# Causal linear attention, then a top-4 mixture of experts with shared expert

A Trainium2 kernel in raw Bass, and a series of changes to it. Each change is traced through the code, then its result is given.

The kernel normalises token tiles of 128 rows, applies causal linear attention with a running state, and then runs a top-4 mixture of 32 experts plus a shared expert. Each engine has its own instruction stream, and `pipelined` drives matching steps on all of them: over `NT` token tiles, over `NJ` expert tiles, and over the groups and rows of the last phase. In a step, `tile_of(skew)` names the tile that is `skew` steps behind, so one step works on several tiles at different stages. Many SBUF buffers rotate by `a.b` or `a.ring`, while the PSUM tensors `pT0`, `pT1`, `pQV`, `pO` and `pS` are shared between stages. Only semaphore counts order the engines; `wait` drops counts of zero or less, and `wait_at_ends` issues a wait only in the peeled first and last steps.

## The inputs

The reference program's inputs, by name, type and shape:

~~~text
L0_attn_X: float32 [2, 2048, 256]
L0_attn_Wq: float32 [256, 256]
L0_attn_Wv: float32 [256, 256]
L0_attn_q_norm_w: float32 [16, 16]
L0_attn_v_norm_w: float32 [16, 16]
L0_ffn_Wg: float32 [256, 32]
L0_ffn_W1: float32 [32, 256, 128]
L0_ffn_W2: float32 [32, 128, 256]
L0_ffn_W3: float32 [32, 256, 128]
L0_ffn_Ws1: float32 [256, 256]
L0_ffn_Ws2: float32 [256, 256]
L0_ffn_Ws3: float32 [256, 256]
~~~

## The kernel

This version passes the check below. Parts that the changes do not touch are left out, as marked.

~~~python
from contextlib import ExitStack
import concourse.bass as bass
from concourse import mybir
F32 = mybir.dt.float32
BF16 = mybir.dt.bfloat16
I32 = mybir.dt.int32
U32 = mybir.dt.uint32
ALU = mybir.AluOpType
ACT = mybir.ActivationFunctionType
AX_X = mybir.AxisListType.X
P = 128
LN_EPS = 1e-5
RMS_EPS = 1e-8
TOP_K = 4
CAP_FACTOR = 4
class Tile:
    def __init__(self, t, ring, turn=None):
        self.t, self.ring = t, ring
        self.b = ring % 2
        self.turn = turn
def pipelined(eng, n, unroll, lead, depth, step, before_loop=None):
    def peeled(i):
        def tile_of(skew):
            return Tile(i - skew, (i - skew) % 4, i // unroll) if 0 <= i - skew < n else None
        step(tile_of)
    def looped(r, k):
        def tile_of(skew):
            return Tile(r * unroll + (k - skew), (k - skew) % unroll if unroll == 4 else (k - skew) % 2, r)
        step(tile_of)
# ... lines 30 to 39 left out
def wait(eng, sem, count, most=None):
    if isinstance(count, int):
        if count <= 0:
            return
        if most is not None:
            count = min(count, most)
    eng.wait_ge(sem, count)
def wait_at_ends(eng, sem, count, most=None):
    if isinstance(count, int):
        wait(eng, sem, count, most)
def build(nc, X, Wq, Wv, q_norm_w, v_norm_w, Wg, W1, W2, W3, Ws1, Ws2, Ws3, out):
    B, L, D = X.shape
    H, d = q_norm_w.shape
    E = Wg.shape[1]
    F = W1.shape[2]
    FS = Ws1.shape[1]
    T = B * L
    NT = T // P
    NTB = L // P
    KC = D // P
    FC = FS // P
    PAIRS = T * TOP_K
    CAP = CAP_FACTOR * PAIRS // E
    NBE = T // P
    NB = E * NBE
    NJ = PAIRS // P + E
    HG = P // d
    NP_ = H // 2
    TG = 512
    NG = T // TG
    assert D == 256 and d == 16 and F == 128 and FS == 256 and E == 32
    ctx = ExitStack()
    with ctx:
        def sb(name, shape, dt=F32):
            return ctx.enter_context(nc.sbuf_tensor(name, shape, dt))
        def pb(name):
            return ctx.enter_context(nc.psum_tensor(name, [P, 512], F32))
        def sem(name):
            return ctx.enter_context(nc.semaphore(name))
        xn2_rows = nc.dram_tensor("xn2_rows", [T, D], F32).ap()
        lists = nc.dram_tensor("lists", [(NB + 1) * P, 1], F32).ap()
        y_rows = nc.dram_tensor("y_rows", [NJ * P, D], F32).ap()
# ... lines 82 to 150 left out
        def part(width):
            cut[0] += width
            assert cut[0] <= E * D
            return arena[:, cut[0] - width:cut[0]]
# ... lines 155 to 166 left out
        A_END = cut[0]
# ... lines 168 to 220 left out
        S = {n: sem(n) for n in names}
# ... lines 222 to 229 left out
        POOL_CONSTS = 27
        def settled(eng, sem, count):
            wait(eng, sem, count)
            if not isinstance(count, int):
                eng.sem_inc(passed[eng.engine], 1)
        block = ctx.enter_context(nc.Block())
        @block.sync
        def _(sp):
# ... lines 238 to 255 left out
            def step(tile_of):
                if (a := tile_of(3)) is not None:
                    wait(sp, S["xn2_done"], a.t + 1)
                    sp.dma_start(xn2_rows.rearrange("(t p) c -> t p c", p=P)[bass.ds(a.t, 1)].rearrange("a p c -> (a p) c"),
                                 xn2[:, a.b, :]).then_inc(stored[a.b], 16)
            pipelined(sp, NT, 2, lead_a, 5, step)
            sp.wait_ge(S["o_ps"], NT)
            sp.wait_ge(S["ot_ps"], NT)
            sp.wait_ge(S["logits_ps"], NT)
# ... lines 265 to 267 left out
            def store_step(tile_of):
                if (a := tile_of(7)) is not None:
                    wait(sp, S["y_done"], a.t + 1)
                    sp.dma_start(y_rows.rearrange("(t p) c -> t p c", p=P)[bass.ds(a.t, 1)].rearrange("a p c -> (a p) c"),
                                 y[:, a.ring, :]).then_inc(put[a.ring], 16)
            pipelined(sp, NJ, 4, 8, 8, store_step)
            def out_step(tile_of):
                if (a := tile_of(0)) is not None:
                    wait(sp, S["summed"], a.t + 1)
                    sp.dma_start(out_tiles[bass.ds(a.t, 1)].rearrange("a p c -> (a p) c"),
                                 xall[:, bass.ds(a.t, 1), :].rearrange("p a c -> p (a c)")).then_inc(final[a.b], 16)
# ... lines 279 to 282 left out
        def _(pool):
            def pool_wait(sem, count, most=None):
                settled(pool, sem, count)
            pool.memset(pad, float(PAIRS)).then_inc(S["consts_pool"], 1)
            c = [1]
            def chain(ins):
                c[0] += 1
                ins.then_inc(S["consts_pool"], 1)
                pool.wait_ge(S["consts_pool"], c[0])
# ... lines 292 to 324 left out
            def scatter(a, k):
                pool.indirect_dma_start(out=lists, out_offset=bass.IndirectOffsetOnAxis(ap=posi[:, a.b, k:k + 1], axis=0),
                                        in_=pid[:, a.b, k:k + 1], in_offset=None).then_inc(scattered[a.b], 16)
            def step(tile_of):
                if (a := tile_of(0)) is not None:
                    pool_wait(S["mean1"], a.t + 1)
                    pool_wait(S["xn_done"], a.t - 1)
                    pool.tensor_scalar(var1[:], mv1[:, a.b, 1:2], LN_EPS, None, ALU.add).then_inc(S["var1_done"], 1)
                    pool_wait(S["var1_done"], a.t + 1)
                    pool.tensor_tensor(rs1[:, a.b:a.b + 1], var1[:], minus_half[:], ALU.pow
                                       ).then_inc(S["rstd1"], 1)
                if (a := tile_of(6)) is not None:
                    pool_wait(scattered[a.b], (a.t - a.b) * 32, None)
                    pool.tensor_copy(pid[:, a.b, :], pair_all[:, bass.ds(a.t, 1), :].rearrange("p a k -> p (a k)")
                                     ).then_inc(S["pid_done"], 1)
                    pool_wait(S["pid_done"], a.t + 1)
                    pool_wait(S["pos_done"], a.t + 1)
                    scatter(a, 0)
                    scatter(a, 1)
                if (a := tile_of(4)) is not None:
                    pool_wait(S["mean2"], a.t + 1)
                    pool_wait(S["xn2_done"], a.t - 1)
                    pool.tensor_scalar(var2[:], mv2[:, a.b, 1:2], LN_EPS, None, ALU.add).then_inc(S["var2_done"], 1)
                    pool_wait(S["var2_done"], a.t + 1)
                    pool.tensor_tensor(rs2[:, a.b:a.b + 1], var2[:], minus_half[:], ALU.pow
                                       ).then_inc(S["rstd2"], 1)
                if (a := tile_of(1)) is not None:
                    pool_wait(S["guess_done"], a.t + 1)
                    pool_wait(S["v_done"], a.t - 1)
                    pool.tensor_scalar(msq[:], ss[:, a.b, :], RMS_EPS, None, ALU.add).then_inc(S["msq_done"], 1)
                    pool.tensor_tensor(gg[:], guess[:], guess[:], ALU.mult).then_inc(S["gg_done"], 1)
                    pool_wait(S["msq_done"], a.t + 1)
                    pool_wait(S["gg_done"], a.t + 1)
                    pool.tensor_tensor(mgg[:], msq[:], gg[:], ALU.mult).then_inc(S["mgg_done"], 1)
                    pool_wait(S["mgg_done"], a.t + 1)
                    pool.tensor_scalar(fac[:], mgg[:], -0.5, 1.5, ALU.mult, ALU.add).then_inc(S["fac_done"], 1)
                    pool_wait(S["fac_done"], a.t + 1)
                    pool.tensor_tensor(rr[:, a.b, :], guess[:], fac[:], ALU.mult).then_inc(S["rms_done"], 1)
                if (a := tile_of(6)) is not None:
                    scatter(a, 2)
                    scatter(a, 3)
                if (a := tile_of(2)) is not None:
                    for j in range(2):
                        pool_wait(S["s_copied"], 2 * a.t + j + 1)
                        v = s_sb[:, j].rearrange("p g r l -> p (g r) l")
                        pool.affine_select(out=v, in_=v, compare_op=ALU.is_ge, fill=0.0, base=0,
                                           pattern=[[0, 4], [1, P]], channel_multiplier=-1).then_inc(S["masked_pool"], 1)
# ... lines 372 to 380 left out
            def expert_step(tile_of):
                if (a := tile_of(1)) is not None:
                    pool_wait(S["xT_ps"], a.t - 3)
                    pool_wait(S["bcopy"], a.t + 1)
                    pool.indirect_dma_start(out=xg[:, a.ring, :], out_offset=None, in_=xn2_rows,
                                            in_offset=bass.IndirectOffsetOnAxis(ap=tok_b[:, a.ring:a.ring + 1], axis=0)
                                            ).then_inc(gathered[a.ring], 16)
            pipelined(pool, NJ, 4, 8, 8, expert_step)
            for b in range(4):
                pool.wait_ge(put[b], 16 * NJ // 4)
            pool.wait_ge(S["hb_ps"], NJ)
            def rows_step(tile_of):
                if (a := tile_of(0)) is not None:
                    pool_wait(S["summed"], a.t - 3)
                    pool_wait(S["rcopy"], a.t + 1)
                    for k in range(TOP_K):
                        pool.indirect_dma_start(out=rows[:, a.ring, k, :], out_offset=None, in_=y_rows,
                                                in_offset=bass.IndirectOffsetOnAxis(ap=row_b[:, a.ring, k:k + 1], axis=0)
                                                ).then_inc(rows_in[a.ring], 16)
            pipelined(pool, NT, 4, 4, 0, rows_step)
        @block.scalar
        def _(act):
            for k in range(KC):
                act.wait_ge(S["wt_ps"], k + 1)
                act.copy(wqv[:, k, :], (pT0, pT1)[k][:]).then_inc(S["wt_done"], 1)
            def step(tile_of):
                if (a := tile_of(5)) is not None:
                    wait(act, S["nmx_done"], a.t + 1)
                    wait(act, S["prob_done"], a.t - 1)
                    act.activation(ex[:, a.b, :], lg[:, a.b, :], ACT.Exp, bias=nmx[:, a.b:a.b + 1], scale=1.0,
                                   accum_out=se[:, a.b:a.b + 1]).then_inc(S["exp_done"], 1)
                if (a := tile_of(1)) is not None:
                    wait(act, S["qv_ps"], a.t + 1)
                    wait(act, S["ss_done"], a.t)
                    act.activation(sq, pQV[:], ACT.Square, scale=float(d) ** -0.5).then_inc(S["sq_done"], 1)
                if (a := tile_of(2)) is not None:
                    wait(act, S["qT_ps"], a.t + 1)
                    wait(act, S["scores_ps"], 4 * a.t)
                    for r in range(2):
                        for g in range(KC):
                            last = act.activation(qm[:, r, g, :], pT1[:, g * P:(g + 1) * P], ACT.Copy,
                                                  scale=mwq[:, r, g:g + 1])
                    last.then_inc(S["qm_done"], 1)
                if (a := tile_of(1)) is not None:
                    wait(act, S["ss_done"], a.t + 1)
                    act.activation(lnm[:], ss[:, a.b, :], ACT.Ln, bias=eps_col[:]).then_inc(S["ln_done"], 1)
                    wait(act, S["ln_done"], a.t + 1)
                    wait(act, S["rms_done"], a.t)
                    act.activation(guess[:], lnm[:], ACT.Exp, scale=-0.5).then_inc(S["guess_done"], 1)
                if (a := tile_of(3)) is not None:
                    wait(act, S["o_ps"], a.t + 1)
                    wait(act, S["ot_ps"], a.t - 1)
                    for g in range(KC):
                        last = act.activation(oT[:, a.b, g, :], pO[:, g * P:(g + 1) * P], ACT.Copy, scale=wvc[:, g:g + 1])
                    last.then_inc(S["oT_done"], 1)
                if (a := tile_of(2)) is not None:
                    wait(act, S["o_ps"], a.t)
                    act.copy(qT, pT1[:, 0:D].rearrange("p (g m) -> p g m", g=KC)).then_inc(S["qT_done"], 1)
                if (a := tile_of(4)) is not None:
                    wait(act, S["x2T_ps"], a.t + 1)
                    wait(act, S["logits_ps"], a.t - 1)
                    src = pT0[:, 0:D].rearrange("p (g m) -> p g m", g=KC)
                    act.copy(x2T[:, a.b], src)
                    act.copy(x2T_all[:].rearrange("p k (t l) -> p k t l", l=P)[:, :, bass.ds(a.t, 1), :].rearrange("p k a l -> p k (a l)"),
                             src).then_inc(S["x2T_done"], 1)
                if (a := tile_of(2)) is not None:
                    for j in range(2):
                        wait(act, S["scores_ps"], 4 * a.t + j + 1)
                        wait(act, S["o_ps"], a.t)
                        act.copy(s_sb[:, j].rearrange("p g r l -> p (g r l)"), pS[j][:]).then_inc(S["s_copied"], 1)
                if (a := tile_of(0)) is not None:
                    wait(act, S["xnT_ps"], a.t + 1)
                    wait(act, S["qv_ps"], a.t - 1)
                    wait(act, S["scores_ps"], 4 * (a.t - 1))
                    act.copy(xnT[:, a.b], pT0[:, 0:D].rearrange("p (g m) -> p g m", g=KC)).then_inc(S["xnT_done"], 1)
                if (a := tile_of(5)) is not None:
                    wait(act, S["rank_ps"], a.t + 1)
                    wait(act, S["placed_done"], a.t)
                    act.copy(rk[:], pT1[:, 0:E]).then_inc(S["rk_done"], 1)
                if (a := tile_of(4)) is not None:
                    wait(act, S["logits_ps"], a.t + 1)
                    wait(act, S["nmx_done"], a.t - 1)
                    wait(act, S["exp_done"], a.t - 1)
                    act.copy(lg[:, a.b, :], pO[:, 0:E]).then_inc(S["lg_done"], 1)
            act.wait_ge(S["wc_in"], 64)
            act.wait_ge(S["consts_pool"], POOL_CONSTS)
            act.wait_ge(S["consts_dve"], 8)
            act.preload_act_table_set("natural_log_exp_and_others")
            pipelined(act, NT, 2, lead_a, 6, step)
            act.preload_act_table(ACT.Silu)
            def expert_step(tile_of):
                if (a := tile_of(4)) is not None:
                    wait(act, S["xT_ps"], a.t + 1)
                    wait(act, S["hb_ps"], a.t - 1)
                    act.copy(xgT[:, a.b], pT0[:, 0:D].rearrange("p (g m) -> p g m", g=KC)).then_inc(S["xT_done"], 1)
                if (a := tile_of(5)) is not None:
                    wait(act, S["hb_ps"], a.t + 1)
                    wait(act, S["ge_done"], a.t - 1)
                    act.activation(sge[:, a.b, :], pS[a.b][:, 0:F], ACT.Silu).then_inc(S["sge_done"], 1)
                if (a := tile_of(7)) is not None:
                    wait(act, S["y_ps"], a.t + 1)
                    wait(act, put[a.ring], (a.t - a.ring) * 4)
                    act.copy(y[:, a.ring, :], pS[2 + a.b][:, 0:D]).then_inc(S["y_done"], 1)
            pipelined(act, NJ, 4, 8, 8, expert_step)
            for b in range(4):
                act.wait_ge(put[b], 16 * NJ // 4)
            def shared_step(tile_of):
                if (a := tile_of(0)) is not None:
                    for m in range(FC):
                        wait(act, S["h_ps"], FC * a.t + m + 1)
                        wait(act, S["gsh_done"], FC * (a.t - 1) + m + 1)
                        act.activation(sg[:, m, :], pS[2 * m][:], ACT.Silu).then_inc(S["silu_done"], 1)
            pipelined(act, NG, 2, 2, 1, shared_step)
        @block.tensor
        def _(pe):
            pe.wait_ge(S["w_in"], 32)
            pe.wait_ge(S["consts_pool"], POOL_CONSTS)
            for k in range(KC):
                for n, w in enumerate((wq_in, wv_in)):
                    for o in range(KC):
                        at = n * D + o * P
                        last = pe.transpose((pT0, pT1)[k][:, at:at + P], w[:, o, k * P:(k + 1) * P], ident[:])
                last.then_inc(S["wt_ps"], 1)
            pe.wait_ge(S["wt_done"], KC)
            pe.wait_ge(S["consts_dve"], 5)
            pe.wait_ge(S["wg_in"], 16)
            def step(tile_of):
                if (a := tile_of(1)) is not None:
                    wait(pe, S["xnT_done"], a.t + 1)
                    wait(pe, S["v_done"], a.t)
                    for k in range(KC):
                        last = pe.matmul(pQV[:], xnT[:, a.b, k, :], wqv[:, k, :], start=(k == 0), stop=(k == KC - 1))
                    last.then_inc(S["qv_ps"], 1)
                if (a := tile_of(4)) is not None:
# ... lines 515 to 517 left out
                    for g in range(KC):
                        last = pe.transpose(pS[3][:, g * P:(g + 1) * P], oT[:, a.b, g, :], ident[:])
                    last.then_inc(S["ot_ps"], 1)
                if (a := tile_of(2)) is not None:
# ... lines 522 to 524 left out
                    for g in range(KC):
                        last = pe.transpose(pT1[:, g * P:(g + 1) * P], qn[:, a.b, g * P:(g + 1) * P], ident[:])
                    last.then_inc(S["qT_ps"], 1)
                if (a := tile_of(3)) is not None:
# ... lines 529 to 534 left out
                    for g in range(KC):
                        pe.matmul(pO[:, g * P:(g + 1) * P], w_bd[:, a.b, g * P:(g + 1) * P], qT[:, g, :],
                                  start=(g == 0), stop=False, skip_group_check=True)
                    for g in range(KC):
                        for r in range(2):
                            for j in range(4):
                                last = pe.matmul(pO[32 * j:32 * j + 32, g * P:(g + 1) * P],
                                                 vp[:, a.b, 4 * g + j, r:r + 2, :], s_sb[:, j, g, r, :],
                                                 start=False, stop=(r == 1), skip_group_check=True)
                    last.then_inc(S["o_ps"], 1)
                if (a := tile_of(2)) is not None:
                    wait(pe, S["v_done"], a.t + 1)
                    wait_at_ends(pe, S["raw_done"], a.t)
                    wait_at_ends(pe, S["x2T_done"], a.t - 2)
                    for g in range(KC):
                        last = pe.matmul(pT0[:, g * P:(g + 1) * P], xn[:, a.b, g * P:(g + 1) * P],
                                         vp[:, a.b, 4 * g:4 * g + 4, 0:3:2, :], start=True, stop=True)
                    last.then_inc(S["state_ps"], 1)
                    wait(pe, S["qm_done"], a.t + 1)
                    wait(pe, S["x2_done"], a.t - 1)
                    wait_at_ends(pe, S["masked"], 2 * a.t)
                    wait_at_ends(pe, S["s_copied"], 2 * a.t)
                for g, j in ((g, j) for g in range(KC) for j in range(4)):
                    if (a := tile_of(2)) is not None:
                        last = pe.matmul(pS[j][:, g * 256:(g + 1) * 256], xnT[32 * j:32 * j + 32, a.b, g, :],
                                         qm[32 * j:32 * j + 32, :, g, :], start=(g == 0), stop=True,
                                         skip_group_check=True)
                        if g == KC - 1:
                            last.then_inc(S["scores_ps"], 1)
                    if (g, j) == (KC - 1, 1) and (a := tile_of(4)) is not None:
                        wait(pe, S["xn2_done"], a.t + 1)
                        wait(pe, S["raw_done"], a.t + 3, NT)
                        wait_at_ends(pe, S["x2T_done"], a.t)
                        for c in range(KC):
                            last = pe.transpose(pT0[:, c * P:(c + 1) * P], xn2[:, a.b, c * P:(c + 1) * P], ident[:])
                        last.then_inc(S["x2T_ps"], 1)
                if (a := tile_of(5)) is not None:
                    wait(pe, S["mask_done"], a.t + 1)
                    wait(pe, S["mcum_done"], a.t)
                    wait(pe, S["qT_done"], a.t + 4, NT)
                    wait_at_ends(pe, S["rk_done"], a.t)
                    pe.matmul(pT1[:, 0:E], tri_bf[:], mask[:, a.b, :], start=True, stop=False)
                    pe.matmul(pT1[:, 0:E], ones_bf[:], mcum[:, a.b, :], start=False, stop=True).then_inc(S["rank_ps"], 1)
                if (a := tile_of(0)) is not None:
                    wait(pe, S["xn_done"], a.t + 1)
                    wait(pe, S["x2T_done"], a.t - 3)
                    wait_at_ends(pe, S["raw_done"], a.t - 1)
                    for g in range(KC):
                        last = pe.transpose(pT0[:, g * P:(g + 1) * P], xn[:, a.b, g * P:(g + 1) * P], ident[:])
                    last.then_inc(S["xnT_ps"], 1)
                if (a := tile_of(4)) is not None:
# ... lines 586 to 593 left out
            pe.wait_ge(S["rk_done"], NT)
            pe.matmul(pT1[:, 0:E], ones_bf[:], mcum[:, NT % 2, :], start=True, stop=True).then_inc(S["cnt_ps"], 1)
            pe.wait_ge(S["tab_blk"], 1)
            for n in range(2):
                last = pe.matmul(pT1[0:1, n * P:(n + 1) * P], ejc[:, n:n + 1], ident[:], start=True, stop=True)
            last.then_inc(S["erow_ps"], 1)
            pe.wait_ge(S["tab_lj_in"], 32)
            pe.transpose(pT0[:, 0:P], lj[:, 0, :], ident[:])
            pe.transpose(pT0[:, P:NJ], lj[0:NJ - P, 1, :], ident[0:NJ - P, 0:NJ - P]).then_inc(S["tab_ps"], 1)
            pe.wait_ge(S["tab_done"], 1)
            pe.wait_ge(S["erow_done"], 1)
            pe.wait_ge(S["w13_in"], 16 * 2 * KC)
            pe.wait_ge(S["w2_in"], 16)
            pe.wait_ge(S["masked"], 2 * NT)
            number = [pe.alloc_register(f"expert{n}") for n in range(4)]
            def load_number(a):
                pe.reg_load(number[a.ring], erow[0:1, bass.ds(a.t, 1)])
            def expert_of(a):
                return nc.s_assert_within(pe.snap(number[a.ring]), 0, E - 1, skip_runtime_bounds_check_because="the table holds experts 0 .. E-1 only")
            def expert_step(tile_of):
                if (a := tile_of(4)) is not None:
                    wait(pe, gathered[a.ring], (a.t - a.ring) * 4 + 16)
                    wait(pe, S["xT_done"], a.t)
                    for g in range(KC):
                        last = pe.transpose(pT0[:, g * P:(g + 1) * P], xg[:, a.ring, g * P:(g + 1) * P], ident[:])
                    last.then_inc(S["xT_ps"], 1)
                if (a := tile_of(5)) is not None:
                    e = expert_of(a)
                    wait(pe, S["xT_done"], a.t + 1)
                    wait(pe, S["ge_done"], a.t - 1)
                    for k in range(KC):
                        last = pe.matmul(pS[a.b][:, 0:2 * F], xgT[:, a.b, k, :],
                                         w13[:, bass.ds(e, 1), k, :, :].rearrange("p a n f -> p (a n f)"),
                                         start=(k == 0), stop=(k == KC - 1))
                    last.then_inc(S["hb_ps"], 1)
                if (a := tile_of(4)) is not None:
                    load_number(a)
                if (a := tile_of(6)) is not None:
                    wait(pe, S["ge_done"], a.t + 1)
                    wait(pe, S["gT_done"], a.t)
                    pe.transpose(pT1[:, 0:P], ge[:, a.b, :], ident[:]).then_inc(S["gT_ps"], 1)
                if (a := tile_of(7)) is not None:
                    e = expert_of(a)
                    wait(pe, S["gT_done"], a.t + 1)
                    wait(pe, S["y_done"], a.t - 1)
                    pe.matmul(pS[2 + a.b][:, 0:D], geT[:, a.b, :],
                              w2[:, bass.ds(e, 1), :].rearrange("p a c -> p (a c)"), start=True, stop=True
                              ).then_inc(S["y_ps"], 1)
            pipelined(pe, NJ, 4, 8, 8, expert_step)
            pe.wait_ge(S["y_done"], NJ)
            pe.wait_ge(S["ws_in"], 48)
            def shared_step(tile_of):
                if (a := tile_of(0)) is not None:
                    for m in range(FC):
                        wait(pe, S["gsh_done"], FC * (a.t - 1) + m + 1)
                        for n in range(2):
                            for k in range(KC):
                                last = pe.matmul(pS[2 * m + n][:], ws13[:, k, n, m * P:(m + 1) * P],
                                                 x2T_all[:, k, bass.ds(a.t * TG, TG)], start=(k == 0), stop=(k == KC - 1))
                        last.then_inc(S["h_ps"], 1)
# ... lines 654 to 663 left out
        def _(dve):
# ... lines 665 to 667 left out
            def chain(ins):
                c[0] += 1
                ins.then_inc(S["consts_dve"], 1)
                dve.wait_ge(S["consts_dve"], c[0])
            chain(dve.tensor_scalar(par_i[:], par_i[:], 4, 1, ALU.logical_shift_right, ALU.bitwise_and))
            chain(dve.tensor_copy(par_f[:, 1:2], par_i[:]))
            chain(dve.tensor_scalar(par_f[:, 0:1], par_f[:, 1:2], -1.0, 1.0, ALU.mult, ALU.add))
            chain(dve.tensor_copy(eidx[:], eidx_i[:]))
            chain(dve.tensor_copy(pair_all[:].rearrange("p t k -> p (t k)"), pair_i[:]))
# ... lines 677 to 682 left out
            def x_tile(a):
                return xall[:, bass.ds(a.t, 1), :].rearrange("p a c -> p (a c)")
            def step(tile_of):
                a0, a1, a2, a4, a5, a6 = (tile_of(s) for s in (0, 1, 2, 4, 5, 6))
                if a0 is not None:
                    dve.bn_stats(st[:], x_tile(a0)).then_inc(S["stats1"], 1)
                if a6 is not None:
                    wait(dve, S["rk_done"], a6.t + 1)
                    dve.tensor_tensor(place[:], rk[:], ebase[:], ALU.add).then_inc(S["placed_done"], 1)
                if a5 is not None:
                    settled(dve, S["lg_done"], a5.t + 1)
# ... lines 694 to 702 left out
                    wait(dve, S["max_done"], a5.t + 1)
                    wait(dve, S["exp_done"], a5.t - 1)
                    dve.tensor_scalar(nmx[:, a5.b:a5.b + 1], m8[:, 0:1], -1.0, None, ALU.mult).then_inc(S["nmx_done"], 1)
                if a6 is not None:
                    wait(dve, S["place_done"], a6.t + 1)
                    dve.tensor_reduce(pos[:], ohr[:], AX_X, ALU.add).then_inc(S["pos_kept"], 1)
                if a6 is not None:
                    wait(dve, S["pos_kept"], a6.t + 1)
                    wait(dve, scattered[a6.b], (a6.t - a6.b) * 32)
                    dve.tensor_copy(posi[:, a6.b, :], pos[:]).then_inc(S["pos_done"], 1)
                    dve.tensor_copy(posi_all[:, bass.ds(a6.t, 1), :].rearrange("p a k -> p (a k)"), pos[:])
                if a5 is not None:
                    t1 = a5.t + 1
                    wait(dve, S["exp_done"], t1)
                    dve.reciprocal(rin[:], se[:, a5.b:a5.b + 1]).then_inc(S["rin_done"], 1)
                if a4 is not None:
                    wait(dve, S["ot_ps"], a4.t + 1)
                    dve.tensor_tensor(x_tile(a4), x_tile(a4), pS[3][:, 0:D], ALU.add).then_inc(S["x2_done"], 1)
                if a5 is not None:
                    wait(dve, S["rin_done"], t1)
                    dve.tensor_scalar(prob[:], ex[:, a5.b, :], rin[:], None, ALU.mult).then_inc(S["prob_done"], 1)
                if a4 is not None:
                    settled(dve, S["x2_done"], a4.t + 1)
                    dve.bn_stats(st2[:], x_tile(a4)).then_inc(S["stats2"], 1)
                if a1 is not None:
                    wait(dve, S["sq_done"], a1.t + 1)
                    wait(dve, S["rms_done"], a1.t - 1)
                    dve.tensor_reduce(ss[:, a1.b, :], sq.rearrange("p (h e) -> p h e", e=d), AX_X, ALU.add
                                      ).then_inc(S["ss_done"], 1)
                if a5 is not None:
                    settled(dve, S["prob_done"], t1)
                    dve.max(t8[:], prob[:]).then_inc(S["top_done"], 1)
                if a4 is not None:
                    settled(dve, S["stats2"], a4.t + 1)
                    dve.bn_aggr(mv2[:, a4.b, :], st2[:]).then_inc(S["mean2"], 1)
                if a5 is not None:
                    settled(dve, S["top_done"], t1)
# ... lines 740 to 744 left out
                if a2 is not None:
                    wait(dve, S["state_ps"], a2.t + 1)
                    dve.scalar_tensor_tensor(out=w_raw[:], in0=w_raw[:], scalar=keep[:, bass.ds(a2.t, 1)], in1=pT0[:, 0:D],
                                             op0=ALU.mult, op1=ALU.add).then_inc(S["raw_done"], 1)
                if a5 is not None:
                    wait(dve, S["ixf_done"], t1)
                    dve.tensor_tensor(oh[:], eidx[:, 0:E].unsqueeze(1).to_broadcast([P, TOP_K, E]),
                                      ixf[:].unsqueeze(2).to_broadcast([P, TOP_K, E]), ALU.is_equal).then_inc(S["oh_done"], 1)
                if a2 is not None:
                    wait(dve, S["raw_done"], a2.t + 1)
                    wait(dve, S["o_ps"], a2.t)
                    dve.scalar_tensor_tensor(out=w_bd[:, 1 - a2.b, :], in0=w_raw[:], scalar=keep[:, bass.ds(a2.t + 1, 1)],
                                             in1=head_mask[:].rearrange("p g c -> p (g c)"), op0=ALU.mult, op1=ALU.mult
                                             ).then_inc(S["state_done"], 1)
                if a5 is not None:
                    wait(dve, S["oh_done"], t1)
                    with nc.allow_low_precision("0 and 1 are exact"):
                        dve.tensor_reduce(mask[:, a5.b, :], oh[:].rearrange("p k e -> p e k"), AX_X, ALU.add
                                          ).then_inc(S["mask_done"], 1)
                if a0 is not None:
# ... lines 765 to 774 left out
                if a5 is not None:
                    wait(dve, S["mask_done"], t1)
                    wait(dve, S["rank_ps"], a5.t)
                    dve.tensor_tensor(mcum[:, 1 - a5.b, :], mcum[:, a5.b, :], mask[:, a5.b, :], ALU.add
                                      ).then_inc(S["mcum_done"], 1)
                if a1 is not None:
                    wait(dve, S["rms_done"], a1.t + 1)
                    wait(dve, S["qT_ps"], a1.t - 1)
                    dve.tensor_tensor(qn[:, a1.b, :].rearrange("p (h e) -> p h e", e=d), pQV[:, 0:D].rearrange("p (h e) -> p h e", e=d),
                                      rr[:, a1.b, 0:H].unsqueeze(2).to_broadcast([P, H, d]), ALU.mult).then_inc(S["qn_done"], 1)
                    wait(dve, S["o_ps"], a1.t - 1)
                    dve.tensor_tensor(vp[:, a1.b, :, 0:3:2, :], pQV[:, D:2 * D].rearrange("p (n r e) -> p n r e", r=2, e=d),
                                      rr[:, a1.b, H:2 * H].rearrange("p (n r) -> p n r", r=2).unsqueeze(3).to_broadcast([P, NP_, 2, d]),
                                      ALU.mult).then_inc(S["v_done"], 1)
                if a2 is not None:
                    for j in (2, 3):
                        wait(dve, S["scores_ps"], 4 * a2.t + j + 1)
                        wait(dve, S["o_ps"], a2.t)
                        dve.tensor_tensor(s_sb[:, j].rearrange("p g r l -> p (g r) l"), pS[j][:].rearrange("p (n l) -> p n l", l=P),
                                          tri[:].unsqueeze(1).to_broadcast([P, 4, P]), ALU.mult).then_inc(S["masked"], 1)
            dve.wait_ge(S["x_first"], 16)
            pipelined(dve, NT, 2, lead_a, 6, step, lambda: dve.wait_ge(S["x_rest"], 16))
            r = [0]
            def tab(ins, done="tabs"):
                r[0] += 1
                ins.then_inc(S["tabs"], 1)
                dve.wait_ge(S["tabs"], r[0])
            dve.wait_ge(S["cnt_ps"], 1)
            tab(dve.tensor_scalar(cnt_i[:], pT1[:, 0:E], float(P - 1), None, ALU.add))
            tab(dve.tensor_scalar(nt_i[:], cnt_i[:], 7, None, ALU.logical_shift_right))
            tab(dve.tensor_copy(ntf[:], nt_i[:]))
# ... lines 806 to 828 left out
            dve.wait_ge(S["erow_ps"], 1)
            dve.tensor_copy(erow[:], pT1[0:1, 0:256]).then_inc(S["erow_done"], 1)
            dve.wait_ge(S["tab_ps"], 1)
            tab(dve.tensor_copy(slot_i[:], pT0[:, 0:NJ]))
# ... lines 833 to 835 left out
            def expert_step(tile_of):
# ... lines 837 to 840 left out
                if (a := tile_of(0)) is not None and a.ring == 2:
                    wait(dve, S["moved_done"], a.turn + 1)
                    dve.tensor_tensor(rowf[:], rowf[:], moved[:], ALU.add).then_inc(S["row_tab"], 1)
                if (a := tile_of(0)) is not None:
                    wait(dve, gathered[a.ring], (a.t - a.ring) * 4)
                    dve.tensor_copy(tok_b[:, a.ring:a.ring + 1], tok_i[:, bass.ds(a.t, 1)]).then_inc(S["bcopy"], 1)
                if (a := tile_of(6)) is not None:
                    wait(dve, S["gT_ps"], a.t + 1)
                    wait(dve, S["y_ps"], a.t - 1)
                    dve.tensor_copy(geT[:, a.b, :], pT1[:, 0:P]).then_inc(S["gT_done"], 1)
                if (a := tile_of(5)) is not None:
                    wait(dve, S["sge_done"], a.t + 1)
                    wait(dve, S["gT_ps"], a.t - 1)
                    dve.tensor_tensor(ge[:, a.b, :], sge[:, a.b, :], pS[a.b][:, F:2 * F], ALU.mult).then_inc(S["ge_done"], 1)
            pipelined(dve, NJ, 4, 8, 8, expert_step)
            tab(dve.tensor_copy(row_i[:].rearrange("p t k -> p (t k)"), rowf[:]))
            QT_ = TG // P
            for t in range(QT_):
                dve.tensor_copy(row_b[:, t, :], row_i[:, t, :]).then_inc(S["rcopy"], 1)
            def group_step(tile_of):
                if (a := tile_of(0)) is not None:
                    for m in range(FC):
                        wait(dve, S["silu_done"], FC * a.t + m + 1)
                        wait(dve, S["z_ps"], QT_ * (a.t - 1))
                        dve.tensor_tensor(gsh[:, a.b, m, :], sg[:, m, :], pS[2 * m + 1][:], ALU.mult).then_inc(S["gsh_done"], 1)
                if (a := tile_of(1)) is not None:
                    for q in range(QT_):
                        t = a.t * QT_ + q
                        xt = xall[:, bass.ds(t, 1), :].rearrange("p a c -> p (a c)")
                        wait(dve, S["z_ps"], t + 1)
                        dve.tensor_tensor(xt, xt, (pQV, pO)[q % 2][:, 0:D], ALU.add).then_inc(S["z_done"], 1)
                        wait(dve, S["z_done"], t + 1)
                        wait(dve, rows_in[q], 16 * TOP_K * (a.t + 1))
# ... lines 874 to 886 left out
_INS = ["L0_attn_X", "L0_attn_Wq", "L0_attn_Wv", "L0_attn_q_norm_w", "L0_attn_v_norm_w", "L0_ffn_Wg", "L0_ffn_W1",
        "L0_ffn_W2", "L0_ffn_W3", "L0_ffn_Ws1", "L0_ffn_Ws2", "L0_ffn_Ws3"]
def kernel(**inputs):
# ... lines 890 to 895 left out
    for name in _INS:
        a = _np.ascontiguousarray(inputs[name])
        arrays[f"in_{name}"] = a
        args.append(nc.dram_tensor(f"in_{name}", a.shape, _mybir.dt.from_np(a.dtype), kind="ExternalInput").ap())
    shape = inputs["L0_attn_X"].shape
    args.append(nc.dram_tensor("out", shape, _mybir.dt.float32, kind="ExternalOutput").ap())
# ... lines 902 to 905 left out
~~~

## The check

Each version is built for the chip and then run in the instruction-level simulator with its race detector on. The run must end, and the outputs must be finite and agree with the reference within bounds. A version can fail by a data race (a PSUM bank conflict among them), a semaphore race, a deadlock, NaN or inf, wrong values, a read of memory that it has not written, or a refusal by the build. The simulator fills memory that was never written with NaN and refuses most reads of bytes that still belong to an earlier tile.

## Change 1, to the kernel above

~~~diff
--- before.py
+++ after.py
@@ -403,6 +403,10 @@
             for k in range(KC):
                 act.wait_ge(S["wt_ps"], k + 1)
                 act.copy(wqv[:, k, :], (pT0, pT1)[k][:]).then_inc(S["wt_done"], 1)
+            def copy_scores(a, j):
+                wait(act, S["scores_ps"], 4 * a.t + j + 1)
+                wait(act, S["o_ps"], a.t)
+                act.copy(s_sb[:, j].rearrange("p g r l -> p (g r l)"), pS[j][:]).then_inc(S["s_copied"], 1)
             def step(tile_of):
                 if (a := tile_of(5)) is not None:
                     wait(act, S["nmx_done"], a.t + 1)
@@ -453,6 +457,8 @@
                     wait(act, S["qv_ps"], a.t - 1)
                     wait(act, S["scores_ps"], 4 * (a.t - 1))
                     act.copy(xnT[:, a.b], pT0[:, 0:D].rearrange("p (g m) -> p g m", g=KC)).then_inc(S["xnT_done"], 1)
+                if (a := tile_of(2)) is not None:
+                    copy_scores(a, 1)
                 if (a := tile_of(5)) is not None:
                     wait(act, S["rank_ps"], a.t + 1)
                     wait(act, S["placed_done"], a.t)
~~~

The change adds a helper `copy_scores` and calls it for `j = 1` after the `xnT` copy, while the existing loop over `j` in `range(2)` stays. Two things are to be checked: whether `s_copied` still reaches `2 * a.t + j + 1` only once the pool's half of `s_sb` is copied, and whether no write to `s_sb[:, 1]` follows or overlaps its `affine_select` for the same tile.

The loop's two copies and the helper's copy each end in `.then_inc(S["s_copied"], 1)`, so a tile now adds three. The pool asks for `2 * a.t + j + 1`. For tile 0 that is 1 and 2, supplied by the loop's copies in order. For tile 1, `j = 0` asks for 3, which tile 0's third copy already supplies, so the count no longer names tile 1's copy.

For `j = 1` both copies write `s_sb[:, 1]`. In tile 0 the repeat waits for `scores_ps` at 2, already met when the loop's copy ran, and for `o_ps` at 0, which `wait` drops. The `xnT` copy in between waits for `xnT_ps`, `qv_ps` and `scores_ps`, all raised by the tensor engine. The scalar engine does not wait for the first copy's `s_copied`, so the two writes are unordered.

The pool, released at 2, can also mask these bytes and have the repeat restore unmasked scores. The two copies clash in tile 0 whatever the pool does, before tile 1's miscount.

Verdict: it fails with a data race.

Result: the version failed with a data race.

~~~text
RaceCondition: Single-core race (core 0)
WRITE(w2) without proper synchronization with prior op WRITE(w2) which is Activation instruction #17, but this WRITE is only synchronized with Activation instructions through #13.
Prior Instruction I-1045 : ACT TensorCopy wait:S[scores_ps]>=2 out=[dt.float32@w2_set+512:[[8192, 128], [1, 512]]] in=[dt.float32@pS1_set:[[512, 128], [1, 512]]]  update:S[s_copied]++1
Current Instruction I-1051 : ACT TensorCopy wait:S[scores_ps]>=2 out=[dt.float32@w2_set+512:[[8192, 128], [1, 512]]] in=[dt.float32@pS1_set:[[512, 128], [1, 512]]]  update:S[s_copied]++1
~~~

## Change 2, to the kernel above

~~~diff
--- before.py
+++ after.py
@@ -554,14 +554,15 @@
                     wait(pe, S["x2_done"], a.t - 1)
                     wait_at_ends(pe, S["masked"], 2 * a.t)
                     wait_at_ends(pe, S["s_copied"], 2 * a.t)
-                for g, j in ((g, j) for g in range(KC) for j in range(4)):
+                for g in range(KC):
                     if (a := tile_of(2)) is not None:
-                        last = pe.matmul(pS[j][:, g * 256:(g + 1) * 256], xnT[32 * j:32 * j + 32, a.b, g, :],
-                                         qm[32 * j:32 * j + 32, :, g, :], start=(g == 0), stop=True,
-                                         skip_group_check=True)
-                        if g == KC - 1:
-                            last.then_inc(S["scores_ps"], 1)
-                    if (g, j) == (KC - 1, 1) and (a := tile_of(4)) is not None:
+                        for j in range(4):
+                            last = pe.matmul(pS[j][:, g * 256:(g + 1) * 256], xnT[32 * j:32 * j + 32, a.b, g, :],
+                                             qm[32 * j:32 * j + 32, :, g, :], start=(g == 0), stop=True,
+                                             skip_group_check=True)
+                            if g == KC - 1:
+                                last.then_inc(S["scores_ps"], 1)
+                    if g == 0 and (a := tile_of(4)) is not None:
                         wait(pe, S["xn2_done"], a.t + 1)
                         wait(pe, S["raw_done"], a.t + 3, NT)
                         wait_at_ends(pe, S["x2T_done"], a.t)
~~~

The change moves the `xn2` transposes into `pT0`, with their waits, from after the `g = 1`, `j = 1` score matmul to between the `g = 0` and `g = 1` groups. Two things are to be checked: whether `xn2_done` and `raw_done` can reach the awaited counts without this step's `scores_ps`, and whether `scores_ps` at `4 * a.t + j + 1` still means `pS[j]` is complete.

With `a = tile_of(4)`, `raw_done` at `a.t + 3` names the update of `tile_of(2)`. That update waits for `state_ps`, raised in this step ahead of every score matmul. The printed path to `xn2_done` runs through `ot_ps`, `x2_done`, `stats2`, `mean2` and `rstd2`, and the `x2_done` wait ahead of the scores already covers this tile. The kernel already has the transposes ahead of the `j = 2` and `j = 3` increments, so only the first two move behind them. The scalar copies that await those two are queued behind `wait(act, S["x2T_ps"], a.t + 1)`, so they cannot feed `xn2_done`. Both counts are reached without this step's scores.

For each `j`, `g = 0` writes columns 0 to 255 of `pS[j]`; `g = 1` writes 256 to 511 and then raises `scores_ps`, with `j` ascending. The Trainium skill's TensorE page states that matmuls complete in program order, so `4 * a.t + j + 1` follows both halves. The transposes between write only `pT0`, after `raw_done` has freed it.

Verdict: it passes the check.

Result: the version passed the check.

## Change 3, to the kernel above

~~~diff
--- before.py
+++ after.py
@@ -403,6 +403,10 @@
             for k in range(KC):
                 act.wait_ge(S["wt_ps"], k + 1)
                 act.copy(wqv[:, k, :], (pT0, pT1)[k][:]).then_inc(S["wt_done"], 1)
+            def copy_scores(a, j):
+                wait(act, S["scores_ps"], 4 * a.t + j + 1)
+                wait(act, S["o_ps"], a.t)
+                act.copy(s_sb[:, j].rearrange("p g r l -> p (g r l)"), pS[j][:]).then_inc(S["s_copied"], 1)
             def step(tile_of):
                 if (a := tile_of(5)) is not None:
                     wait(act, S["nmx_done"], a.t + 1)
@@ -444,15 +448,14 @@
                     act.copy(x2T_all[:].rearrange("p k (t l) -> p k t l", l=P)[:, :, bass.ds(a.t, 1), :].rearrange("p k a l -> p k (a l)"),
                              src).then_inc(S["x2T_done"], 1)
                 if (a := tile_of(2)) is not None:
-                    for j in range(2):
-                        wait(act, S["scores_ps"], 4 * a.t + j + 1)
-                        wait(act, S["o_ps"], a.t)
-                        act.copy(s_sb[:, j].rearrange("p g r l -> p (g r l)"), pS[j][:]).then_inc(S["s_copied"], 1)
+                    copy_scores(a, 0)
                 if (a := tile_of(0)) is not None:
                     wait(act, S["xnT_ps"], a.t + 1)
                     wait(act, S["qv_ps"], a.t - 1)
                     wait(act, S["scores_ps"], 4 * (a.t - 1))
                     act.copy(xnT[:, a.b], pT0[:, 0:D].rearrange("p (g m) -> p g m", g=KC)).then_inc(S["xnT_done"], 1)
+                if (a := tile_of(2)) is not None:
+                    copy_scores(a, 1)
                 if (a := tile_of(5)) is not None:
                     wait(act, S["rank_ps"], a.t + 1)
                     wait(act, S["placed_done"], a.t)
~~~

The change splits the scalar engine's score copies, leaving `j = 0` in place and issuing `j = 1` after the `xnT` copy. Two things are to be checked: whether `xnT_ps` can reach its awaited count without this step's second `s_copied` increment, and whether the loop, where `wait_at_ends` issues nothing, still orders the `pS[1]` copy before the next tile's score matmuls.

Let `tile_of(0)` be tile n, so `tile_of(2)` is tile n - 2. The `xnT` copy waits for `xnT_ps` at n + 1 and `scores_ps` at `4 * (a.t - 1)`, the four score increments of tile n - 2. Ahead of those scores the tensor engine asks, at the ends, for `s_copied` at 2n - 4, which is earlier tiles' copies. The postponed increment is number 2n - 2. The pool asks for it in its `j = 1` `affine_select`, which stands behind the `rstd1` work for tile n. Neither awaited count therefore needs it, and the scalar engine reaches the second copy.

In the loop the next tile's scores still issue `wait(pe, S["qm_done"], a.t + 1)`. The `qm` activations that raise it belong to the next scalar step, behind `copy_scores(a, 1)`. The Trainium skill's PSUM page calls ScalarE's queue a strict FIFO whose updates fire on completion, so `pS[1]` is read first. The helper keeps `o_ps` at `a.t`, and `s_copied` still gains two per tile, `j = 0` first.

Verdict: it passes the check.

Result: the version passed the check.

## Change 4, to the kernel above

~~~diff
--- before.py
+++ after.py
@@ -617,6 +617,10 @@
                     for g in range(KC):
                         last = pe.transpose(pT0[:, g * P:(g + 1) * P], xg[:, a.ring, g * P:(g + 1) * P], ident[:])
                     last.then_inc(S["xT_ps"], 1)
+                if (a := tile_of(6)) is not None:
+                    wait(pe, S["ge_done"], a.t + 1)
+                    wait(pe, S["gT_done"], a.t)
+                    pe.transpose(pT1[:, 0:P], ge[:, a.b, :], ident[:]).then_inc(S["gT_ps"], 1)
                 if (a := tile_of(5)) is not None:
                     e = expert_of(a)
                     wait(pe, S["xT_done"], a.t + 1)
@@ -629,10 +633,6 @@
                 if (a := tile_of(4)) is not None:
                     load_number(a)
                 if (a := tile_of(6)) is not None:
-                    wait(pe, S["ge_done"], a.t + 1)
-                    wait(pe, S["gT_done"], a.t)
-                    pe.transpose(pT1[:, 0:P], ge[:, a.b, :], ident[:]).then_inc(S["gT_ps"], 1)
-                if (a := tile_of(7)) is not None:
                     e = expert_of(a)
                     wait(pe, S["gT_done"], a.t + 1)
                     wait(pe, S["y_done"], a.t - 1)
~~~

The change moves the `ge` transpose ahead of the `pS[a.b]` matmuls and issues the `w2` matmul at `tile_of(6)` instead of `tile_of(7)`. Two things are to be checked: whether `gT_done` can reach `a.t + 1` within the step without anything the tensor engine issues later, and whether `y_done` at `a.t - 1` keeps the earlier matmul off a `pS[2 + a.b]` still being read.

Let `tile_of(6)` be tile n. `gT_done` reaches n + 1 through `dve.tensor_copy(geT[:, a.b, :], pT1[:, 0:P])`. That copy waits for `gT_ps` at n + 1, raised by the transpose earlier in this step, and `y_ps` at n - 1, raised by tile n - 2's matmul two steps back. In the vector step it stands ahead of the `ge` product of `tile_of(5)`, so it needs nothing from that tile. The transpose's `ge_done` at n + 1 comes from the previous vector step. The count is reached without any later tensor instruction.

Tile n's `w2` matmul writes `pS[2 + a.b]`, last used by tile n - 2. `y_done` at n - 1 counts the scalar copies of tiles 0 to n - 2, so that bank has been read out. Tile n - 2's copy runs in the previous scalar step and waits for a matmul already issued and, through `put[a.ring]`, for the store of tile n - 6. The register `number[a.ring]` for tile n was loaded two steps back; this step loads tile n + 2, a different one of four.

Verdict: it passes the check.

Result: the version passed the check.
